# A change to a kernel

A Trainium2 kernel in raw Bass. Each change is traced through the code before it is run; then its result is given, and at the end why.

## The inputs

The reference program's inputs, by name, type and shape:

~~~text
x: float32 [4, 512, 512]
ctx_2048: float32 [4, 512, 512]
g_xattn: float32 [2]
g_ffn: float32 [2]
L0_xattn_w: float32 [512]
L0_xattn_u: float32 [512]
L0_ffn_w1: float32 [2048, 512]
L0_ffn_w2: float32 [2048, 512]
L0_ffn_w3: float32 [512, 2048]
L1_xattn_wq: float32 [512, 512]
L1_xattn_bq: float32 [512]
L1_xattn_wkv: float32 [1024, 512]
L1_xattn_bkv: float32 [1024]
L1_xattn_wp: float32 [512, 512]
L1_xattn_bp: float32 [512]
L1_ffn_gamma: float32 [512]
L1_ffn_W: float32 [512, 512]
~~~

## The kernel

This version passes the check below. Parts that the changes do not touch are left out, as marked.

~~~python
from contextlib import ExitStack
import concourse.bass as bass
from concourse import mybir
F32 = mybir.dt.float32
F16 = mybir.dt.float16
ALU = mybir.AluOpType
ACT = mybir.ActivationFunctionType
AX = mybir.AxisListType
P = 128
BATCH, SEQ, D = 4, 512, 512
TOK = BATCH * SEQ // P
TB = SEQ // P
DB = D // P
FF = 2048
FB = FF // P
FC = FF // 512
GS = 64
NG = 512 // GS
# ... lines 19 to 21 left out
RND = 12582912.0
# ... lines 23 to 25 left out
def up_to(eng, sem, value):
    if isinstance(value, int) and value <= 0:
        return
    eng.wait_ge(sem, value)
# ... lines 30 to 32 left out
    def link(self, ins):
        ins.then_inc(self.sem, 1)
        self.n += 1
        self.eng.wait_ge(self.sem, self.base + self.n)
    def turn(self, per_turn, k):
        self.before, self.per_turn = self.base + self.n, per_turn
# ... lines 39 to 42 left out
def flamingo_kernel(nc, x, ctx_2048, g_xattn, g_ffn, w, u, w1, w2, w3, wq, bq, wkv, bkv, wp, bp, gamma, wl, out):
    stack = ExitStack()
    with stack:
# ... lines 46 to 58 left out
        X = sb("X", [P, TOK, D], F32)
# ... lines 60 to 66 left out
        bp_all = sb("bp_all", [P, D], F32)
# ... lines 68 to 78 left out
        SA, C2, EPSH, C3, WS, LSC, TMPS = (ffs[:, n:n + 1] for n in range(8, 15))
# ... lines 80 to 100 left out
        def part(count, dt, pat=None, **kw):
            n16 = count * (2 if dt == F32 else 1)
            a = B[:, used[0]:used[0] + n16]
            used[0] += n16
            assert used[0] <= NB, used[0]
            if dt == F32:
                a = a.bitcast(F32)
            return a.rearrange(pat, **kw) if pat else a
# ... lines 109 to 115 left out
        wst = [part(3 * 512, F32, "p (w d) -> p w d", w=3) for _ in range(2)]
# ... lines 117 to 119 left out
        ER, FT, EV, SUMW, SUMV, IOTA, UE0, UEV = (T32[:, n, :] for n in range(2, 10))
        UE = [UE0, part(512, F32)]
        YT = part(512, F32)
        JUNK = part(512, F32)
        KF = part(512, F32)
        KHL = [part(2 * 512, F16, "p (h s) -> p h s", h=2) for _ in range(2)]
        VO = [part(512, F32) for _ in range(2)]
        ints = [XN[:, 0:2, :].rearrange("p t d -> p (t d)").bitcast(F16).rearrange("p (k d) -> p k d", k=DB),
                XN[:, 2:4, :].rearrange("p t d -> p (t d)").bitcast(F16).rearrange("p (k d) -> p k d", k=DB),
                CH]
        wl_raw = VT
        used[0] = 0
        PXN, PT, PD = part(512, F32), part(512, F32), part(512, F32)
# ... lines 133 to 139 stand in the diff
        HT = [part(1024, F16, "p (n t) -> p n t", t=P) for _ in range(FC)]
        gsm = part(64, F32, "p (n g) -> p n g", g=NG)
        at = used[0]
        KS = A[:, 0:8192].rearrange("p (h s) -> p h s", h=HEADS)
        QS = A[:, 8192:16384].rearrange("p (h s) -> p h s", h=HEADS)
        PR = [A[:, 16384 + 1024 * n:16384 + 1024 * (n + 1)].bitcast(F32) for n in range(8)]
        QALL = part(2 * DB * TOK * P, F16, "p (h k s) -> p h k s", h=2, k=DB)
        LX, LI = part(D, F32), part(D, F16)
        LT = part(D, F16, "p (k t) -> p k t", k=DB)
        SXB, DIAG = part(P, F32), part(P, F32)
        QF, QB = part(D, F32, "p (k t) -> p k t", k=DB), part(D, F32, "p (k t) -> p k t", k=DB)
        QM, QSC, QR = part(4, F32), part(4, F32), part(4, F32)
        VB = part(TB * D, F32, "p (t d) -> p t d", t=TB)
# ... lines 153 to 159 left out
        OM, OSC, OR, OST = (part(TOK, F32) for _ in range(4))
        used[0] = 0
        OALL = part(TOK * D, F32, "p (t d) -> p t d", t=TOK)
        ACC = [part(SEQ, F32) for _ in range(HG)]
# ... lines 164 to 173 left out
        bank = [stack.enter_context(nc.psum_tensor(f"bank{n}", [P, 512], F32)) for n in range(8)]
# ... lines 175 to 179 left out
        dve_step, act_step, pool_step = sem("dve_step"), sem("act_step"), sem("pool_step")
# ... lines 181 to 197 left out
        a_ps, b_ps, silu_done, h_done, t_done, u_done = sem("a_ps"), sem("b_ps"), sem("silu_done"), sem("h_done"), sem("t_done"), sem("u_done")
        d_done, hi_done, lo_done = sem("d_done"), sem("hi_done"), sem("lo_done")
        hT_in, xT_in = [sem(f"hT_in{j}") for j in range(FC)], [sem(f"xT_in{a}") for a in range(2)]
        down_ps, down_read, ff_done = sem("down_ps"), sem("down_read"), sem("ff_done")
        area_free = sem("area_free")
        st3, rstd3, qs3, rnd3, li3, diag3 = sem("st3"), sem("rstd3"), sem("qs3"), sem("rnd3"), sem("li3"), sem("diag3")
# ... lines 204 to 208 left out
        acc_done, sum_ps, x_biased = sem("acc_done"), sem("sum_ps"), sem("x_biased")
# ... lines 210 to 236 left out
        def there(u):
            return not isinstance(u, int) or u >= 0
# ... lines 239 to 246 left out
        def _(sp):
            for to, frm in ((vrows[0:4, :], by_block(w)), (vrows[4:8, :], by_block(u)), (vrows[8:12, :], by_block(bq)),
                            (vrows[12:16, :], by_block(bkv[0:D])),
                            (TG[:, 0:2], on_all(g_xattn, 2)), (TG[:, 2:4], on_all(g_ffn, 2)),
                            (bv_all[:, :], on_all(bkv[D:2 * D], D)), (bp_all[:, :], on_all(bp, D)),
# ... lines 252 to 254 left out
            sp.dma_start(X[:, 0:TB, :], x_rows[:, 0:TB, :]).then_inc(x_in[0], 16)
# ... lines 256 to 259 left out
            for b in range(1, BATCH):
                sp.dma_start(X[:, TB * b:TB * b + TB, :], x_rows[:, TB * b:TB * b + TB, :]).then_inc(x_in[b], 16)
# ... lines 262 to 298 left out
            def turn_x(i, a):
                sp.wait_ge(xhi, i + 1)
                sp.wait_ge(xlo, i + 1)
                up_to(sp, b_ps, FC * (i - 1))
                sp.dma_start_transpose(XQT[a], PHL.rearrange("p h d -> p (h d)")).then_inc(xT_in[a], 16)
            def turn_h(i, j):
                sp.wait_ge(hi_done, FC * i + j + 1)
                sp.wait_ge(lo_done, FC * i + j + 1)
                up_to(sp, down_ps, FC * i + j - 3)
# ... lines 308 to 310 left out
            for i in range(TOK):
                for j in range(FC):
# ... lines 313 to 315 left out
            sp.wait_ge(b_ps, FC * TOK)
            def load_kv(b, g, first):
                if not first:
# ... lines 319 to 325 left out
            def load_q(b, g):
# ... lines 327 to 329 left out
                for slot, part_ in ((0, 0), (1, 1), (2, 0)):
                    for j in range(HG):
                        sp.dma_start(QS[DH * slot:DH * slot + DH, HG * g + j, :],
                                     QALL[DH * j:DH * j + DH, part_, g, bass.ds(b * SEQ, SEQ)]
# ... lines 334 to 342 left out
            def feed(b, first, last):
                for g in range(DB):
                    at_b, at_g = (b, DB - 1) if g == 0 else (b + 1, g - 1)
                    if not (first and g == 0 or last and g > 0):
# ... lines 347 to 351 left out
            def store(s, live):
                if live(s - LAG):
                    u = s - LAG
                    sp.wait_ge(z_added, u + 1)
                    sp.dma_start(out_rows[:, bass.ds(u * 2, 2), :], X[:, bass.ds(u * 2, 2), :]).then_inc(out_done, 16)
# ... lines 357 to 359 left out
        def _(pool):
# ... lines 361 to 372 left out
            for b in range(BATCH):
                cols = slice(TB * b, TB * b + TB)
                pool.wait_ge(stats_ready, b + 1)
                step.link(nc.gpsimd.tensor_scalar(rs[:, cols], mv[:, cols, 1], 1.0, LN_EPS, ALU.mult, ALU.add))
                step.link(nc.gpsimd.tensor_tensor(rs[:, cols], rs[:, cols], half[:, cols], ALU.pow))
                step.link(nc.gpsimd.tensor_tensor(shift[:, cols], mv[:, cols, 0], rs[:, cols], ALU.mult))
                nc.gpsimd.tensor_scalar(shift[:, cols], shift[:, cols], -1.0, 0.0, ALU.mult, ALU.add).then_inc(rstd_ready, 1)
            pool.wait_ge(vec_act, 2)
            def low_context(b, k):
# ... lines 382 to 386 left out
                nc.gpsimd.tensor_tensor(CL[:, k, :], VT[:, k, :], CH[:, k, :], ALU.subtract).then_inc(ctx_lo, 1)
# ... lines 388 to 398 left out
            def mix(b, first, last):
                for k in range(DB):
# ... lines 401 to 415 left out
                    nc.gpsimd.tensor_tensor(KHL[k % 2][:, 1, :], KF, KHL[k % 2][:, 0, :],
                                            ALU.subtract).then_inc(key_lo, 1)
# ... lines 418 to 427 left out
            def prep(i):
                pool.wait_ge(st2, i + 1)
                step.link(nc.gpsimd.tensor_tensor(rs1[:, 0:1], mv1[:, 0, 1:2], eps[:, 0:1], ALU.add))
                step.link(nc.gpsimd.tensor_tensor(rs1[:, 0:1], rs1[:, 0:1], half[:, 0:1], ALU.pow))
                step.link(nc.gpsimd.tensor_tensor(nm1[:, 0:1], mv1[:, 0, 0:1], rs1[:, 0:1], ALU.mult))
                nc.gpsimd.tensor_tensor(sh1[:, 0:1], held[:, 1:2], nm1[:, 0:1], ALU.subtract).then_inc(rstd2, 1)
            def prep_lo(i):
                pool.wait_ge(xhl, i + 1)
                pool.wait_ge(xhi, i + 1)
                nc.gpsimd.tensor_tensor(PHL[:, 1, :], PD, PHL[:, 0, :], ALU.subtract).then_inc(xlo, 1)
            def lo_part(i, j):
                c = FC * i + j
                pool.wait_ge(d_done, c + 1)
                pool.wait_ge(hi_done, c + 1)
                up_to(pool, hT_in[j], i * 16)
                nc.gpsimd.tensor_tensor(HLb[j][:, 1, :], Db[j % 2], HLb[j][:, 0, :], ALU.subtract).then_inc(lo_done, 1)
            def q_rstd(u):
                pool.wait_ge(st3, u + 1)
                step.link(nc.gpsimd.tensor_tensor(rs1[:, 1:2], mv1[:, 1, 1:2], eps[:, 0:1], ALU.add))
                step.link(nc.gpsimd.tensor_tensor(rs1[:, 1:2], rs1[:, 1:2], half[:, 0:1], ALU.pow))
                step.link(nc.gpsimd.tensor_tensor(nm1[:, 1:2], mv1[:, 1, 0:1], rs1[:, 1:2], ALU.mult))
                nc.gpsimd.tensor_tensor(sh1[:, 1:2], held[:, 1:2], nm1[:, 1:2], ALU.subtract).then_inc(rstd3, 1)
            def q_diag(u):
# ... lines 451 to 460 stand in the diff
                cols = bass.ds(u * P, P)
                nc.gpsimd.tensor_tensor(QALL[:, 1, :, cols], QB, QALL[:, 0, :, cols], ALU.subtract).then_inc(q_lo, 1)
            prep(0)
            prep(1)
            prep_lo(0)
            def tiles(k, last):
                for a in range(2):
# ... lines 468 to 486 stand in the diff
                step.turn(12, k - 2)
# ... lines 488 to 507 stand in the diff
                    for t in (1, 2):
                        for j in range(HG):
                            pool.wait_ge(exp_done, n * 16 + HG * t + j + 1)
                            if t == 1:
                                up_to(pool, sum_ps, n)
                            else:
# ... lines 514 to 520 stand in the diff
                    nc.gpsimd.tensor_tensor(FR, FV, half[:, 0:2], ALU.pow).then_inc(f_ready, 1)
                if live(s - 1):
                    u = s - 1
                    pool.wait_ge(ro_ready, u + 1)
                    on_both = lambda v: v[:, :].rearrange("p (a d) -> p a d", a=1).to_broadcast([P, 2, D])
                    nc.gpsimd.tensor_tensor(RO, RO, on_both(swp_all), ALU.mult).then_inc(ro_scaled, 1)
                    pool.wait_ge(ro_scaled, u + 1)
                    nc.gpsimd.tensor_tensor(held[:, 0:1], held[:, 1:2], held[:, 1:2], ALU.add)
                    rows = X[:, bass.ds(u * 2, 2), :]
                    nc.gpsimd.tensor_tensor(rows, rows, RO, ALU.add).then_inc(x3_ready, 1)
            pipeline(pool, out_step)
        @block.scalar
        def _(act):
            step = Chain(act, act_step)
            act.wait_ge(wkv_in, 16)
            nc.scalar.activation(wkv_hi, wkv_raw, ACT.Copy, scale=WUP).then_inc(wkv_hi_done, 1)
# ... lines 537 to 558 left out
            def normed(b):
                act.wait_ge(rstd_ready, BATCH)
                up_to(act, kT_ps, DB * b)
                for t in range(TB):
                    i = b * TB + t
                    last_ = nc.scalar.activation(XN[:, t, :], X[:, bass.ds(i, 1), :].rearrange("p a d -> p (a d)"),
                                                 ACT.Identity, bias=shift[:, bass.ds(i, 1)], scale=rs[:, bass.ds(i, 1)])
# ... lines 566 to 572 left out
            def weights_out(b, k):
                s = b * DB + k
                act.wait_ge(wT_ps, s + 1)
                rows = bass.ds(s * P, P)
                nc.scalar.copy(W1T[:, :, rows], bank16[4][:, 0:512].rearrange("p (k r) -> p k r", k=DB))
                nc.scalar.copy(W2T[:, :, rows], bank16[4][:, 512:1024].rearrange("p (k r) -> p k r", k=DB))
                nc.scalar.copy(W3T[:, DB * k:DB * k + DB, bass.ds(b * P, P)],
                               bank16[5][:, 0:512].rearrange("p (k r) -> p k r", k=DB)).then_inc(wT_out, 1)
            def mix(b, first, last):
                for k in range(DB):
# ... lines 583 to 591 left out
                    if not (first and k == 0):
# ... lines 593 to 595 left out
                    nc.scalar.activation(KF, bank[6][:, :], ACT.Identity, bias=BK[:, k:k + 1],
# ... lines 597 to 608 left out
                    for n in range(3):
                        ins = nc.scalar.activation(JUNK, wst[k % 2][:, n, :], ACT.Abs,
                                                   accum_out=absw[:, n, bass.ds(s, 1)])
# ... lines 612 to 627 left out
            row = lambda i: X[:, bass.ds(i, 1), :].rearrange("p a d -> p (a d)")
            def prep_norm(i):
                act.wait_ge(rstd2, i + 1)
                up_to(act, xt_done, i)
                nc.scalar.activation(PXN, row(i), ACT.Identity, bias=sh1[:, 0:1], scale=rs1[:, 0:1]).then_inc(pxn_done, 1)
            def prep_round(i):
                act.wait_ge(xt_done, i + 1)
                nc.scalar.activation(PT, PT, ACT.Copy, bias=RND).then_inc(xu_done, 1)
            def prep_hi(i):
                act.wait_ge(xhl, i + 1)
                nc.scalar.copy(PHL[:, 0, :], PD).then_inc(xhi, 1)
            def silu(c, q):
                act.wait_ge(a_ps, c + 1)
                up_to(act, h_done, c - 1)
# ... lines 642 to 648 stand in the diff
                nc.scalar.copy(HLb[j][:, 0, :], Db[j % 2]).then_inc(hi_done, 1)
            def q_norm(u):
                act.wait_ge(rstd3, u + 1)
                up_to(act, li3, u)
                nc.scalar.activation(LX, row(u), ACT.Identity, bias=sh1[:, 1:2], scale=rs1[:, 1:2]).then_inc(lx_done, 1)
            def q_round(u):
                act.wait_ge(qs3, u + 1)
                nc.scalar.activation(LX, LX, ACT.Copy, bias=RND, scale=QR[:, 0:1]).then_inc(rnd3, 1)
            def q_operands(u):
                act.wait_ge(sx_ps, u + 1)
                up_to(act, qp_ps, u)
                up_to(act, qf_ready, u)
                nc.scalar.copy(LT.rearrange("p k t -> p (k t)"), bank16[4][:, 0:D])
                nc.scalar.copy(SXB, bank[4][:, D // 2:D // 2 + P]).then_inc(lt_out, 1)
            def q_bias(u):
                act.wait_ge(qf_ready, u + 1)
                up_to(act, q_lo, u)
                for k in range(DB):
                    last_ = nc.scalar.activation(QB[:, k, :], QF[:, k, :], ACT.Identity, bias=BQ[:, k:k + 1],
                                                 scale=SWQP[:, k:k + 1])
                last_.then_inc(qb_ready, 1)
                act.wait_ge(qb_ready, u + 1)
                nc.scalar.copy(QALL[:, 0, :, bass.ds(u * P, P)], QB).then_inc(q_hi, 1)
            prep_norm(0)
# ... lines 673 to 718 stand in the diff
            def c_out(b, g):
                n = b * DB + g
                act.wait_ge(c_ps, n + 1)
                up_to(act, c_in, n * 32)
                nc.scalar.copy(CT[0:8, :], bank16[4][0:8, 0:512]).then_inc(ct_ready, 1)
            def ot_out(b, g):
                n = b * DB + g
                act.wait_ge(pv_tile, n * TB + TB)
                up_to(act, o_ps, n)
                nc.scalar.copy(OT, bank[6][:, :]).then_inc(ot_ready, 1)
            def attend(b, first, last):
                for g in range(DB):
                    n = b * DB + g
                    for t in range(TB):
                        if t == 0 and not (first and g == 0):
# ... lines 734 to 748 left out
            def out_step(s, live):
                if live(s):
                    for t in range(2):
                        row = OALL[:, bass.ds(s * 2 + t, 1), :].rearrange("p a d -> p (a d)")
                        last = nc.scalar.activation(row, row, ACT.Copy, bias=RND, scale=OR[:, bass.ds(s * 2 + t, 1)])
                    last.then_inc(o_rounded, 1)
                if live(s - 1):
                    act.wait_ge(w_ps, s)
                    up_to(act, x3_ready, s - 1)
                    for t in range(2):
                        last = nc.scalar.activation(RO[:, t, :], bank[t][:, :], ACT.Copy,
                                                    scale=OST[:, bass.ds((s - 1) * 2 + t, 1)])
# ... lines 761 to 769 left out
                if live(s - 2):
                    act.wait_ge(zs_ready, s - 1)
                    for t in range(2):
                        last = nc.scalar.activation(Z[:, t, :], Z[:, t, :], ACT.Copy, bias=RND, scale=ZR[:, t:t + 1])
# ... lines 774 to 777 left out
        def _(pe):
# ... lines 779 to 782 left out
            for g, (src, _, n) in enumerate(T_GROUPS):
# ... lines 784 to 793 left out
                rows = src.rearrange("p (t k d) -> p t k d", k=DB, d=P)
                for t in range(2):
                    for k in range(DB):
                        last = turn(bank16[g % 4][:, (DB * t + k) * P:(DB * t + k + 1) * P], rows[:, 2 * n + t, k, :],
# ... lines 798 to 835 left out
            def mix(b, first, last):
                for k in range(DB):
# ... lines 838 to 842 left out
                    if k == 0 and not first:
# ... lines 844 to 867 left out
                            last_ = turn(bank16[4 + q // 8][:, q % 8 * P:q % 8 * P + P], wsg[:, n, j * P:j * P + P],
                                         id16[:, :])
                    last_.then_inc(wT_ps, 1)
            context_turn(0)
            key_turn(0, 0)
            batches(pe, mix)
            y_turn(DB * BATCH - 1)
            pe.wait_ge(means_in, 1)
            mm(bank[7][:, 0:3], ones[:, :], PART[:, 0:3], start=True, stop=True).then_inc(means_ps, 1)
            pe.wait_ge(ff_scales, 1)
            def up(i, j, k, a, c):
                if j == 0:
                    x_turned(pe, k, a)
# ... lines 881 to 889 stand in the diff
                    last.then_inc(ready, 1)
            def down(i, j, q):
                pe.wait_ge(hT_in[j], (i + 1) * 16)
                if j == 0:
                    up_to(pe, down_read, i - 1)
                for m in range(2 * DB):
                    last = mm(bank[5 + q][:, :], HT[j][:, m, :], W3T[:, DB * j + m % DB, :],
                              start=(j == 0 and m == 0), stop=(j == FC - 1 and m == 2 * DB - 1))
                last.then_inc(down_ps, 1)
            def q_turn(u):
                pe.wait_ge(li3, u + 1)
                up_to(pe, lt_out, u)
                for k in range(DB):
                    turn(bank16[4][:, k * P:k * P + P], LI[:, k * P:k * P + P], id16[:, :])
                pe.wait_ge(diag3, u + 1)
                mm(bank[4][:, D // 2:D // 2 + P], ones[:, :], DIAG, start=True, stop=True).then_inc(sx_ps, 1)
            def q_project(u):
                pe.wait_ge(lt_out, u + 1)
                up_to(pe, qf_ready, u)
                for k in range(DB):
                    for j in range(DB):
                        last_ = mm(bank[7][:, k * P:k * P + P], WQT[:, j, k * P:k * P + P], LT[:, j, :],
                                   start=(j == 0), stop=(j == DB - 1))
                last_.then_inc(qp_ps, 1)
            def tiles(k, first, last):
                for a in range(2):
# ... lines 916 to 925 stand in the diff
            tiles(1, False, False)
# ... lines 927 to 941 stand in the diff
                if n == 0:
                    pe.wait_ge(kv_in[g], b * 64 + 64)
                    pe.wait_ge(q_in[g], b * 192 + 192)
                up_to(pe, row_max, (b * DB + g) * 16 + n - 1)
                mm(bank[n % 2][:, :], QS[0:96, HG * g + j, t * P:t * P + P], KS[0:96, HG * g + j, :],
                   start=True, stop=True).then_inc(row_ps, 1)
            def c_turn(b, g):
                n = b * DB + g
                pe.wait_ge(c_parts, n + 1)
                up_to(pe, den_ready, n - 1)
                for t in range(TB):
                    last_ = turn(bank16[4][0:8, t * P:t * P + P], NHL[:, t, :, :].rearrange("p h j -> p (h j)"), id16[:, :])
# ... lines 954 to 997 left out
            def attend(b, first, last):
                for g in range(DB):
                    opening, closing = first and g == 0, last and g == DB - 1
                    n = 0
                    for t in range(TB):
                        j = 0
                        for what in ORDER[t].split():
                            if what == "r":
                                if not closing:
                                    rows(*following(b, g), n)
# ... lines 1008 to 1019 left out
            pe.wait_ge(down_read, TOK)
            pe.wait_ge(h_done, FC * TOK)
            pe.wait_ge(qf_ready, TOK)
            for n in range(16):
                rows(0, 0, n)
# ... lines 1025 to 1066 left out
        def _(dve):
            step = Chain(dve, dve_step)
            link = step.link
            ts, tt, stt = nc.vector.tensor_scalar, nc.vector.tensor_tensor, nc.vector.scalar_tensor_tensor
            reduce, recip = nc.vector.tensor_reduce, nc.vector.reciprocal
# ... lines 1072 to 1075 left out
            link(tt(UP, U_, NWP, ALU.subtract))
# ... lines 1077 to 1079 left out
            def stats(i):
                nc.vector.bn_stats(st[:, bass.ds(i, 1), :], X[:, bass.ds(i, 1), :])
            dve.wait_ge(wkv_hi_done, 1)
            stt(wkv_lo, wkv_raw, WUP, wkv_hi, ALU.mult, ALU.subtract).then_inc(wkv_lo_done, 1)
            for b in range(1):
                dve.wait_ge(x_in[b], 16)
                for t in range(TB):
                    last = nc.vector.bn_stats(st[:, TB * b + t, :], X[:, TB * b + t, :])
# ... lines 1088 to 1097 left out
            reduce(ABSM[:, 0:4], wq_raw, AX.X, ALU.max, apply_absolute_value=True)
            link(reduce(ABSM[:, 4:8], wp_raw, AX.X, ALU.max, apply_absolute_value=True))
            link(ts(SWQP, ABSM, 1.0 / 127.0, 1e-8, ALU.mult, ALU.max))
            link(recip(RWQP, SWQP))
            for n, raw in enumerate((wq_raw, wp_raw)):
                for k in range(DB):
                    last = ts(raw[:, k, :], raw[:, k, :], RWQP[:, 4 * n + k:4 * n + k + 1], RND, ALU.mult, ALU.add)
                link(last)
                ts(ints[n], raw, RND, 127.0, ALU.subtract, ALU.min).then_inc(ints_done, 1)
# ... lines 1107 to 1109 left out
            link(ts(LSC, bank[6][:, 0:1], 1.0 / (D * D), 1e-5, ALU.mult, ALU.add))
            link(recip(WS, LSC))
            dve.wait_ge(wl_sum, 1)
            link(ts(wl_raw, wl_raw, WS, RND, ALU.mult, ALU.add))
            link(ts(wl_raw, wl_raw, RND, -1.0, ALU.subtract, ALU.max))
# ... lines 1115 to 1120 left out
            for b in range(1, BATCH):
                dve.wait_ge(x_in[b], 16)
                for t in range(TB):
                    last = nc.vector.bn_stats(st[:, TB * b + t, :], X[:, TB * b + t, :])
# ... lines 1125 to 1134 left out
            def residual(b, k):
                dve.wait_ge(yT_ps, b * DB + k + 1)
                rows = X[:, bass.ds(b * TB, TB), k * P:k * P + P]
                stt(rows, bank[3][:, :].rearrange("p (t c) -> p t c", t=TB), TG[:, 0:1], rows,
                    ALU.mult, ALU.add).then_inc(mixed, 1)
            def mix(b, first, last):
                for k in range(DB):
# ... lines 1142 to 1145 left out
                    tt(EV, E[k % 2], VT[:, k, :], ALU.mult).then_inc(ev_ready, 1)
                    nc.vector.tensor_tensor_scan(SUMW, DEC[:, k:k + 1].to_broadcast([P, SEQ]), E[k % 2], 0.0,
                                                 ALU.mult, ALU.add)
                    dve.wait_ge(ev_ready, s + 1)
                    nc.vector.tensor_tensor_scan(SUMV, DEC[:, k:k + 1].to_broadcast([P, SEQ]), EV, 0.0,
                                                 ALU.mult, ALU.add).then_inc(scans_done, 1)
                    dve.wait_ge(scans_done, s + 1)
                    dve.wait_ge(ue_ready, s + 1)
                    stt(UE[k % 2][:, 1:SEQ], SUMW[:, 0:SEQ - 1], US[:, k:k + 1], UE[k % 2][:, 1:SEQ], ALU.mult, ALU.add)
                    dve.wait_ge(uev_ready, s + 1)
                    stt(UEV[:, 1:SEQ], SUMV[:, 0:SEQ - 1], US[:, k:k + 1], UEV[:, 1:SEQ], ALU.mult, ALU.add)
# ... lines 1157 to 1159 left out
                    if not (first and k == 0):
                        residual(*preceding(b, k))
# ... lines 1162 to 1166 left out
                    stt(VO[k % 2], bank[7][:, :], 1.0 / WUP, bv_all[:, :], ALU.mult, ALU.add).then_inc(val_sb, 1)
# ... lines 1168 to 1173 left out
            residual(BATCH - 1, DB - 1)
            link(tt(bp_all[:, :], bp_all[:, :], TG[:, 1:2].to_broadcast([P, D]), ALU.mult))
            dve.wait_ge(abs_done, DB * BATCH)
            reduce(PART[:, 0:3], absw[:, :, :], AX.X, ALU.add).then_inc(means_in, 1)
            dve.wait_ge(means_ps, 1)
            link(ts(MEAN[:, 0:3], bank[7][:, 0:3], 1.0 / (FF * D), 1e-30, ALU.mult, ALU.max))
            link(tt(C3, MEAN[:, 0:1], MEAN[:, 1:2], ALU.mult))
# ... lines 1181 to 1183 left out
            link(tt(C3, TMPS, MEAN[:, 2:3], ALU.mult))
            link(tt(C3, C3, TG[:, 2:3], ALU.mult))
            link(ts(TMPS, MEAN[:, 0:1], 8.0 * XUP, None, ALU.mult))
            link(recip(C2, TMPS))
# ... lines 1188 to 1195 left out
            ts(TMPS, MEAN[:, 0:1], 1.0, None, ALU.mult).then_inc(ff_scales, 1)
            dve.wait_ge(ff_scales, 1)
            grouped = lambda a: a.rearrange("p (g e) -> p g e", g=NG)
            spread = lambda n: gsm[:, n, :].rearrange("p (g e) -> p g e", e=1).to_broadcast([P, NG, GS])
            def prep_stats(i):
                nc.vector.memset(held[:, 3:4], 0.0)
                link(nc.vector.bn_stats(st1[:, 0, :], X[:, bass.ds(i, 1), :].rearrange("p a d -> p (a d)")))
                nc.vector.memset(held[:, 2:3], 0.0)
                nc.vector.bn_aggr(mv1[:, 0, :], st1[:, 0, :]).then_inc(st2, 1)
            def prep_max(i):
                dve.wait_ge(pxn_done, i + 1)
                link(reduce(gsm[:, 4, :], grouped(PXN), AX.X, ALU.max, apply_absolute_value=True))
# ... lines 1208 to 1231 stand in the diff
                else:
                    dve.wait_ge(down_ps, (i + 1) * FC)
# ... lines 1234 to 1239 stand in the diff
                nc.vector.bn_aggr(mv1[:, 1, :], st1[:, 1, :]).then_inc(st3, 1)
            def q_max(u):
                dve.wait_ge(lx_done, u + 1)
                up_to(dve, diag3, u)
                link(reduce(QM[:, 0:1], LX, AX.X, ALU.max, apply_absolute_value=True))
                link(ts(QSC[:, 0:1], QM[:, 0:1], 1.0 / 127.0, 1e-8, ALU.mult, ALU.max))
                recip(QR[:, 0:1], QSC[:, 0:1]).then_inc(qs3, 1)
            def q_ints(u):
                dve.wait_ge(rnd3, u + 1)
                up_to(dve, sx_ps, u)
                ts(LI, LX, RND, 127.0, ALU.subtract, ALU.min).then_inc(li3, 1)
            def q_full(u):
                dve.wait_ge(qp_ps, u + 1)
                up_to(dve, q_hi, u)
                tt(QF, bank[7][:, :].rearrange("p (k t) -> p k t", k=DB),
# ... lines 1255 to 1289 stand in the diff
                step.turn(38, k - 2)
# ... lines 1291 to 1311 stand in the diff
            def maxima(b, g, n):
                r = (b * DB + g) * 16 + n
                j, t = n // TB, n % TB
                dve.wait_ge(row_ps, r + 1)
                reduce(NMX[:, t, j:j + 1], bank[n % 2][:, :], AX.X, ALU.max, negate=True).then_inc(row_max, 1)
            def max_parts(b, g):
                dve.wait_ge(row_max, (b * DB + g) * 16 + 16)
                up_to(dve, c_ps, b * DB + g)
                link(nc.vector.tensor_copy(NHL[:, :, 0, :], NMX))
                tt(NHL[:, :, 1, :], NMX, NHL[:, :, 0, :], ALU.subtract).then_inc(c_parts, 1)
            def sums_out(b, g):
                n = b * DB + g
                dve.wait_ge(sum_ps, n + 1)
# ... lines 1325 to 1331 left out
            def normalize(b, g):
# ... lines 1333 to 1335 left out
                tt(OALL[:, bass.ds(b * TB, TB), g * P:g * P + P].rearrange("p t (j e) -> p t j e", j=HG),
# ... lines 1337 to 1339 left out
            def attend(b, first, last):
                for g in range(DB):
                    opening, closing = first and g == 0, last and g == DB - 1
# ... lines 1343 to 1353 left out
                    if not first:
# ... lines 1355 to 1357 left out
                        reduce(OM[:, bass.ds(i, 1)], OALL[:, bass.ds(i, 1), :], AX.X, ALU.max, apply_absolute_value=True)
# ... lines 1359 to 1371 left out
            link(reduce(OM[:, TOK - TB:TOK], OALL[:, TOK - TB:TOK, :], AX.X, ALU.max, apply_absolute_value=True))
# ... lines 1373 to 1375 left out
            pair = lambda a, u: a[:, bass.ds(u * 2, 2), :]
            row = lambda u, t: flat(X[:, bass.ds(u * 2 + t, 1), :])
            def o_ints(u):
                dve.wait_ge(o_rounded, u + 1)
                up_to(dve, oi_ps, u)
                ts(OI, pair(OALL, u), RND, 127.0, ALU.subtract, ALU.min).then_inc(oi_ready, 1)
            def z_stats(u):
# ... lines 1383 to 1391 left out
                ts(FV, mv1[:, 0:2, 1], 1.0 + 1e-6, 1e-6 * LN_EPS, ALU.mult, ALU.add).then_inc(st4, 1)
            def z_scales(u):
                dve.wait_ge(f_ready, u + 1)
                up_to(dve, zi_ready, u)
                for t in range(2):
                    last_ = stt(Z[:, t, :], row(u, t), mv1[:, t, 0:1], gam_all[:, :], ALU.subtract, ALU.mult)
                link(last_)
                link(reduce(ZM, Z, AX.X, ALU.max, apply_absolute_value=True))
                link(tt(ZAM, ZM, FR, ALU.mult))
                link(ts(ZAM, ZAM, 1e-5, None, ALU.add))
                link(recip(ZR, ZAM))
                stt(ZR, ZR, 127.0, FR, ALU.mult, ALU.mult).then_inc(zs_ready, 1)
            def z_ints(u):
                dve.wait_ge(z_rounded, u + 1)
                up_to(dve, zi_ps, u)
                ts(ZI, Z, RND, 127.0, ALU.subtract, ALU.min).then_inc(zi_ready, 1)
            def z_add(u):
                dve.wait_ge(z_ps, u + 1)
                for t in range(2):
                    last_ = stt(row(u, t), bank[2 + t][:, :], ZSC[:, t:t + 1], row(u, t), ALU.mult, ALU.add)
# ... lines 1412 to 1452 left out
~~~

## The check

Each version is built for the chip and then run in the instruction-level simulator with its race detector on. The run must end, and the outputs must be finite and agree with the reference within bounds. A version can fail by a data race, a semaphore race, a deadlock, NaN or inf, wrong values, a read of memory that it has not written, or a refusal by the build. The simulator fills memory that was never written with NaN and refuses most reads of bytes that still belong to an earlier tile. The race detector takes semaphore waits and drains, with what follows from them, as order. Queue order serves between TensorE's matmuls and transposes, except in the row-tile case below; on another engine it does not order a compute instruction's write after an earlier compute instruction's read, whatever the distance. It also counts as data races, when nothing orders them, two engines on one PSUM bank and 32-partition quadrant, reads included; two matmuls from different row tiles of one tiling mode into one bank and quadrant; and two Pool instructions in which different Q7 cores both read or both write the same 16 partitions, the cores being counted from each operand's start partition. A wait on an engine's compute instruction covers its earlier compute instructions. Most reads of SBUF or PSUM bytes last written under another tensor's name are refused, padding included.

## Change 1, to the kernel above

~~~diff
--- before.py
+++ after.py
@@ -133,7 +133,6 @@
         PHL = part(1024, F16, "p (h d) -> p h d", h=2)
         XQT = [part(1024, F16, "p (n t) -> p n t", t=P) for _ in range(2)]
         SAb = [part(512, F32) for _ in range(2)]
-        Hb = [part(512, F32) for _ in range(2)]
         Tb = [part(512, F32) for _ in range(2)]
         Db = [part(512, F32) for _ in range(2)]
         HLb = [part(1024, F16, "p (h d) -> p h d", h=2) for _ in range(FC)]
@@ -451,10 +450,6 @@
                 pool.wait_ge(qs3, u + 1)
                 up_to(pool, sx_ps, u)
                 nc.gpsimd.tensor_tensor(DIAG, id32[:, :], QSC[:, 0:1].to_broadcast([P, P]), ALU.mult).then_inc(diag3, 1)
-            def x_bias(u):
-                pool.wait_ge(qs3, u + 1)
-                rows = X[:, bass.ds(u, 1), :].rearrange("p a d -> p (a d)")
-                nc.gpsimd.tensor_tensor(rows, rows, bp_all[:, :], ALU.add).then_inc(x_biased, 1)
             def q_low(u):
                 pool.wait_ge(q_hi, u + 1)
                 nc.gpsimd.tensor_tensor(held[:, 0:1], held[:, 1:2], held[:, 1:2], ALU.add)
@@ -468,19 +463,17 @@
                     i = 2 * k + a
                     for j in range(FC):
                         if j == 0 and there(i - 3):
-                            x_bias(i - 3)
-                        if j == 0 and there(i - 2):
-                            q_rstd(i - 2)
+                            q_diag(i - 3)
                         if j == 1 and not (last and a == 1):
                             x_turned(pool, k, a)
                             prep_lo(i + 1)
                         if j == 1 and not last:
                             prep(i + 2)
-                        if j == 3 and there(i - 2):
-                            q_diag(i - 2)
+                        if j == 2 and there(i - 2):
+                            q_rstd(i - 2)
+                        if j == 2 and there(i - 4):
+                            q_low(i - 4)
                         lo_part(i, j)
-                        if j == 3 and there(i - 3):
-                            q_low(i - 3)
             tiles(0, False)
             tiles(1, False)
             with pool.Fori(2, TOK // 2 - 1) as k:
@@ -488,20 +481,18 @@
                 tiles(k, False)
             step.turns_over(TOK // 2 - 3)
             tiles(TOK // 2 - 1, True)
+            q_diag(TOK - 3)
             q_rstd(TOK - 2)
-            x_bias(TOK - 3)
-            q_low(TOK - 3)
+            q_low(TOK - 4)
             q_diag(TOK - 2)
             q_rstd(TOK - 1)
-            x_bias(TOK - 2)
+            q_low(TOK - 3)
+            q_diag(TOK - 1)
             q_low(TOK - 2)
-            q_diag(TOK - 1)
-            x_bias(TOK - 1)
             q_low(TOK - 1)
             pool.wait_ge(q_lo, TOK)
             nc.gpsimd.memset(KS[96:98, :, :], 1.0).then_inc(ks_ones, 1)
             pool.wait_ge(ks_ones, 1)
-            pool.wait_ge(x_biased, TOK)
             def add_weights(b, first, last):
                 for g in range(DB):
                     n = b * DB + g
@@ -514,7 +505,10 @@
                                 pool.wait_ge(acc_done, n * 8 + j + 1)
                             nc.gpsimd.tensor_tensor(ACC[j], PR[j] if t == 1 else ACC[j], PR[(HG * t + j) % 8],
                                                     ALU.add).then_inc(acc_done, 1)
+                    rows = X[:, bass.ds(n, 1), :].rearrange("p a d -> p (a d)")
+                    nc.gpsimd.tensor_tensor(rows, rows, bp_all[:, :], ALU.add).then_inc(x_biased, 1)
             batches(pool, add_weights)
+            pool.wait_ge(x_biased, TOK)
             def out_step(s, live):
                 if live(s - 2):
                     pool.wait_ge(st4, s - 1)
@@ -642,7 +636,8 @@
                 nc.scalar.activation(SAb[q], bank[q][:, :], ACT.Silu, scale=SA).then_inc(silu_done, 1)
             def round_up(c, q):
                 act.wait_ge(t_done, c + 1)
-                nc.scalar.activation(Tb[q], Tb[q], ACT.Copy, bias=RND).then_inc(u_done, 1)
+                act.wait_ge(silu_done, c + 1)
+                nc.scalar.activation(bank[q][:, :], Tb[q], ACT.Copy, bias=RND).then_inc(u_done, 1)
             def high(i, j):
                 act.wait_ge(d_done, FC * i + j + 1)
                 up_to(act, hT_in[j], i * 16)
@@ -673,46 +668,47 @@
             prep_round(0)
             prep_hi(0)
             prep_norm(1)
-            def tiles(k, first, last):
+            silu(0, 0)
+            def tiles(k, last):
                 for a in range(2):
                     i = 2 * k + a
                     more = not (last and a == 1)
                     for j in range(FC):
                         c = FC * i + j
-                        n = FC * a + j
-                        silu(c, j % 2)
+                        if j == 0 and there(i - 3):
+                            q_round(i - 3)
                         if more and j == 0:
                             prep_round(i + 1)
                         if more and j == 1:
                             x_turned(act, k, a)
                             prep_hi(i + 1)
-                        if j == 3 and there(i - 2):
-                            q_round(i - 2)
-                        if not (first and n < 1):
-                            high(*((i, j - 1) if j else (i - 1, FC - 1)))
-                        round_up(c, j % 2)
-                        if j == 1 and there(i - 3):
-                            q_operands(i - 3)
-                        if j == 1 and there(i - 2):
-                            q_norm(i - 2)
+                        if j == 1 and there(i - 4):
+                            q_bias(i - 4)
                         if j == 2 and not last:
                             prep_norm(i + 2)
+                        if j == 3 and there(i - 2):
+                            q_norm(i - 2)
                         if j == 3 and there(i - 3):
-                            q_bias(i - 3)
-            tiles(0, True, False)
-            tiles(1, False, False)
+                            q_operands(i - 3)
+                        round_up(c, j % 2)
+                        if more or j < FC - 1:
+                            silu(c + 1, (j + 1) % 2)
+                        high(i, j)
+            tiles(0, False)
+            tiles(1, False)
             with act.Fori(2, TOK // 2 - 1) as k:
-                tiles(k, False, False)
-            tiles(TOK // 2 - 1, False, True)
-            high(TOK - 1, FC - 1)
+                tiles(k, False)
+            tiles(TOK // 2 - 1, True)
+            q_round(TOK - 3)
+            q_bias(TOK - 4)
+            q_norm(TOK - 2)
             q_operands(TOK - 3)
-            q_norm(TOK - 2)
+            q_round(TOK - 2)
+            q_norm(TOK - 1)
             q_bias(TOK - 3)
-            q_round(TOK - 2)
             q_operands(TOK - 2)
-            q_norm(TOK - 1)
+            q_round(TOK - 1)
             q_bias(TOK - 2)
-            q_round(TOK - 1)
             q_operands(TOK - 1)
             q_bias(TOK - 1)
             act.wait_ge(area_free, 1)
@@ -881,9 +877,9 @@
                 q = j % 2
                 for n, (wt, ready) in enumerate(((W1T, a_ps), (W2T, b_ps))):
                     if n == 0:
-                        up_to(pe, silu_done, c - 1)
+                        up_to(pe, d_done, c - 1)
                     else:
-                        up_to(pe, h_done, c - 1)
+                        up_to(pe, t_done, c - 1)
                     for m in range(2 * DB):
                         last = mm(bank[2 * n + q][:, :], XQT[a][:, m, :], wt[:, m % DB, j * 512:j * 512 + 512],
                                   start=(m == 0), stop=(m == 2 * DB - 1))
@@ -916,10 +912,10 @@
                     i = 2 * k + a
                     for j in range(FC):
                         up(i, j, k, a, FC * i + j)
-                        if j == 1 and there(i - 3):
+                        if j == 0 and there(i - 4):
+                            q_project(i - 4)
+                        if j == 2 and there(i - 3):
                             q_turn(i - 3)
-                        if j == 2 and there(i - 3):
-                            q_project(i - 3)
                         if not (first and a == 0):
                             down(i - 1, j, 1 - a)
             tiles(0, True, False)
@@ -927,15 +923,17 @@
             with pe.Fori(2, TOK // 2 - 1) as k:
                 tiles(k, False, False)
             tiles(TOK // 2 - 1, False, True)
+            q_project(TOK - 4)
             down(TOK - 1, 0, 1)
+            down(TOK - 1, 1, 1)
             q_turn(TOK - 3)
-            down(TOK - 1, 1, 1)
+            down(TOK - 1, 2, 1)
+            down(TOK - 1, 3, 1)
             q_project(TOK - 3)
-            for j in range(2, FC):
-                down(TOK - 1, j, 1)
-            for u in (TOK - 2, TOK - 1):
-                q_turn(u)
-                q_project(u)
+            q_turn(TOK - 2)
+            q_project(TOK - 2)
+            q_turn(TOK - 1)
+            q_project(TOK - 1)
             pe.wait_ge(area_free, 1)
             def rows(b, g, n):
                 j, t = n // TB, n % TB
@@ -1208,24 +1206,27 @@
                 link(ts(gsm[:, 5, :], gsm[:, 4, :], 1.0 / 127.0, LN_EPS / 127.0, ALU.mult, ALU.max))
                 link(recip(gsm[:, 6, :], gsm[:, 5, :]))
                 ts(gsm[:, 7, :], gsm[:, 5, :], XUP, None, ALU.mult)
+            def prep_quant(i):
                 tt(grouped(PT), grouped(PXN), spread(6), ALU.mult).then_inc(xt_done, 1)
             def prep_scaled(i):
                 dve.wait_ge(xu_done, i + 1)
                 up_to(dve, xlo, i)
                 stt(grouped(PD), grouped(PT), RND, spread(7), ALU.subtract, ALU.mult).then_inc(xhl, 1)
             def hidden(c, q):
+                H = bank[2 + q][:, :]
                 dve.wait_ge(b_ps, c + 1)
                 dve.wait_ge(silu_done, c + 1)
-                stt(Hb[q], bank[2 + q][:, :], C2, SAb[q], ALU.mult, ALU.mult).then_inc(h_done, 1)
+                up_to(dve, d_done, c)
+                stt(H, H, C2, SAb[q], ALU.mult, ALU.mult).then_inc(h_done, 1)
                 dve.wait_ge(h_done, c + 1)
-                link(reduce(gsm[:, 0, :], grouped(Hb[q]), AX.X, ALU.max, apply_absolute_value=True))
+                link(reduce(gsm[:, 0, :], grouped(H), AX.X, ALU.max, apply_absolute_value=True))
                 link(ts(gsm[:, 1, :], gsm[:, 0, :], 1.0 / 127.0, EPSH, ALU.mult, ALU.max))
                 link(recip(gsm[:, 2, :], gsm[:, 1, :]))
-                tt(grouped(Tb[q]), grouped(Hb[q]), spread(2), ALU.mult).then_inc(t_done, 1)
+                tt(grouped(Tb[q]), grouped(H), spread(2), ALU.mult).then_inc(t_done, 1)
             def scaled(c, q):
                 dve.wait_ge(u_done, c + 1)
                 up_to(dve, lo_done, c - 1)
-                stt(grouped(Db[q]), grouped(Tb[q]), RND, spread(1), ALU.subtract, ALU.mult).then_inc(d_done, 1)
+                stt(grouped(Db[q]), grouped(bank[q][:, :]), RND, spread(1), ALU.subtract, ALU.mult).then_inc(d_done, 1)
             def residual(i, q):
                 if isinstance(i, int):
                     dve.wait_ge(down_ps, FC * (i + 1))
@@ -1234,6 +1235,7 @@
                 rows = X[:, bass.ds(i, 1), :].rearrange("p a d -> p (a d)")
                 stt(rows, bank[5 + q][:, :], C3, rows, ALU.mult, ALU.add).then_inc(down_read, 1)
             def q_stats(u):
+                dve.wait_ge(down_read, u + 1)
                 nc.vector.memset(held[:, 3:4], 0.0)
                 link(nc.vector.bn_stats(st1[:, 1, :], X[:, bass.ds(u, 1), :].rearrange("p a d -> p (a d)")))
                 nc.vector.memset(held[:, 2:3], 0.0)
@@ -1255,35 +1257,36 @@
                    SXB.rearrange("p (a t) -> p a t", a=1).to_broadcast([P, DB, P]), ALU.mult).then_inc(qf_ready, 1)
             prep_stats(0)
             prep_max(0)
+            prep_quant(0)
             prep_stats(1)
             prep_scaled(0)
             prep_max(1)
+            prep_quant(1)
             def tiles(k, first, last):
                 for a in range(2):
                     i = 2 * k + a
                     for j in range(FC):
                         c = FC * i + j
-                        n = FC * a + j
-                        if j == 0 and not first:
-                            residual(i - 2, a)
-                        if not (first and n < 1):
-                            scaled(c - 1, (j + 1) % 2)
-                            dve.wait_ge(d_done, c)
                         hidden(c, j % 2)
                         if j == 0 and not (last and a == 1):
                             prep_scaled(i + 1)
-                        if j == 0 and there(i - 2):
+                        if j == 1 and not first:
+                            residual(i - 2, a)
+                        if j == 3 and not last:
+                            prep_quant(i + 2)
+                        scaled(c, j % 2)
+                        if j == 0 and not last:
+                            prep_stats(i + 2)
+                        if j == 0 and there(i - 3):
+                            q_ints(i - 3)
+                        if j == 0 and there(i - 4):
+                            q_full(i - 4)
+                        if j == 1 and there(i - 2):
                             q_stats(i - 2)
-                        if j == 1 and not last:
-                            prep_stats(i + 2)
-                        if j == 2 and there(i - 3):
-                            q_full(i - 3)
-                        if j == 2 and there(i - 2):
-                            q_max(i - 2)
-                        if j == 3 and not last:
+                        if j == 2 and not last:
                             prep_max(i + 2)
                         if j == 3 and there(i - 2):
-                            q_ints(i - 2)
+                            q_max(i - 2)
             tiles(0, True, False)
             tiles(1, False, False)
             with dve.Fori(2, TOK // 2 - 1) as k:
@@ -1291,21 +1294,19 @@
                 tiles(k, False, False)
             step.turns_over(TOK // 2 - 3)
             tiles(TOK // 2 - 1, False, True)
-            C = FC * TOK
-            scaled(C - 1, 1)
             residual(TOK - 2, 0)
-            dve.wait_ge(down_read, TOK - 1)
             q_stats(TOK - 2)
+            q_ints(TOK - 3)
+            q_full(TOK - 4)
+            q_max(TOK - 2)
+            residual(TOK - 1, 1)
+            q_stats(TOK - 1)
             q_full(TOK - 3)
-            q_max(TOK - 2)
             q_ints(TOK - 2)
-            residual(TOK - 1, 1)
-            dve.wait_ge(down_read, TOK)
-            q_stats(TOK - 1)
             link(ts(LSC, LSC, 1.0 / 127.0, None, ALU.mult))
             ts(LSC, LSC, TG[:, 3:4], None, ALU.mult).then_inc(area_free, 1)
+            q_max(TOK - 1)
             q_full(TOK - 2)
-            q_max(TOK - 1)
             q_ints(TOK - 1)
             q_full(TOK - 1)
             flat = lambda a: a.rearrange("p a d -> p (a d)")
~~~

### Trace

1. Diff, in order.
- Hb (two F32 parts, 2048 halfwords of B) goes.
- Pool: x_bias leaves the FF tiles. q_diag moves to i-3 at j 0, q_rstd to j 2, q_low to i-4 at j 2, and the tail is redone. The row add moves into add_weights, one row per n.
- ACT: round_up writes bank[q]; silu runs one c ahead; high(i, j) runs in its own step; the q stages move.
- PE: bank q now waits d_done, bank 2+q waits t_done. q_project moves to i-4, q_turn to j 2.
- DVE: hidden works in place in bank[2+q]; scaled reads bank[q] and runs in the same step; prep_quant is split off; residual moves to j 1; q_stats gains a down_read wait; the tail is redone.

2. Layout. New B offsets in halfwords: PXN/PT/PD 3072, PHL 4096, XQT 6144, SAb 8192, Tb 10240, Db 12288, HLb 16384, HT 20480, gsm 20608. So `at` = 20608 and QALL starts there. OALL takes 16384 and ACC, with HG = 4 (DB groups over 16 heads), another 4096, ending at 20480. That is 128 below QALL, so live queries are untouched. What lines 164 to 173 place is left out. ACC now lies exactly over HT; Pool writes it only after exp_done, which follows row matmuls queued behind the last down on PE. No printed overlap is live.

3. Bank q, c = 0, 1, 2. PE writes bank 0 and signals a_ps 1; silu(0) reads; round_up(0) waits t_done 1 and `act.wait_ge(silu_done, c + 1)`, then overwrites bank 0; scaled(0) waits u_done 1. up for c = 2 waits d_done 1, meaning scaled(0) is done, which implies u_done and silu_done. At c = 63 it waits d_done 62, scaled(61). Reader, writer and matmul are strictly ordered.

4. Bank 2+q. Does PE overwrite H during the reduce or tt? c = 2 waits t_done 1, set by the last reader of H(0). The in-place stt waits b_ps; the reduce follows `dve.wait_ge(h_done, c + 1)`. Operand legality: each stt or tt has one PSUM tensor input, the other (SAb, gsm spread) being in SBUF, and PSUM writes are fp32. ACT writing fp32 to PSUM is also allowed by the Trainium skill's PSUM page. The next matmul has start=True, so engine-written data is replaced.

5. SBUF reuse. SAb: silu(c+1) waits h_done c, so hidden(c-1) has read that slot. Tb and gsm 1, 2: hidden(c) waits d_done c, which implies u_done c and t_done c, so round_up(c-2), scaled(c-1) and the prior tt are finished. Db: scaled(c) waits lo_done c-1, and lo_part waited for hi_done. The removed `dve.wait_ge(d_done, c)` survives as up_to inside hidden.

6. prep split. gsm 6 is written by a linked recip at j 2 and read at j 3. gsm 7 is last read by prep_scaled(i+1) at j 0, with h_done waits before prep_max(i+2). PT: prep_quant(i+2) comes after prep_scaled(i+1), which waited xu_done, and later h_done waits cover its read. PXN: prep_norm(i+2) waits xt_done i+2, set by prep_quant(i+1) a tile earlier; prep_norm(1) needs xt_done 1 from prep_quant(0). prep_stats at j 0: the shared rs1 and sh1 were read by prep_norm(i+1), and DVE had waited pxn_done i+2 in prep_max(i+1). These closures hold in tile 0 as well.

7. Can silu(c+1) before high(i, j) lock? At j = 3 it needs up(i+1, 0), hence turn_x(i+1), whose place on SP is in unprinted lines. The old ACT also queued silu(i+1, 0) before high(i, 3), so the dependency has not become stricter. up for c+1 needs d_done c only, and down(i-1, j) needs transposes of tile i-1, whose highs are already issued.

8. q schedule for row u. q_stats, q_rstd, q_norm, q_max in tile u+2 at j 1, 2, 3, 3; q_round, q_ints, q_diag in u+3 at j 0; q_turn j 2; q_operands j 3; q_project and q_full in u+4 at j 0; q_bias j 1; q_low j 2. Each wait names a stage placed earlier, or placed on its producer ahead of the dependent round_up or scaled. QR: q_max(u) follows q_ints(u-1), which waited rnd3. LX: q_norm waits li3 u. rs1 and sh1 column 1: q_stats(u) follows q_max(u-1), which waited lx_done. held column 0 in consecutive q_low: q_bias waits q_lo u before raising q_hi, ordering the two writes.

9. Fori at k = 2: i = 4 gives i-4 = 0, q_project(0) with lt_out 1 from tile 3. At k = 1, i = 3 starts q_round(0) and q_diag(0); i-4 is skipped. Link counts: DVE per tile 12 + 1 + 1 + 3 + 2 = 19, twice is 38. Pool 3 + 3 = 6 per tile, 12. Both match step.turn.

10. Tail, i = 15 done: q_project, q_full, q_bias, q_low reached 11; q_ints, q_round, q_diag, q_turn, q_operands 12; q_stats, q_rstd, q_norm, q_max 13. Every remaining index appears once per engine. Is there a cycle? ACT q_norm(15) needs li3 15, from q_ints(14), behind q_full(13), which needs qp_ps 14 and q_hi 13; q_project(13) needs lt_out 14, already issued by ACT, and q_bias(12) precedes. It also needs rstd3 16, via residual(15) and down_ps 64. q_operands(14) needs q_turn(14) with diag3 15, on Pool before q_rstd(15). q_operands(15) needs q_ints(15) and q_diag(15), which need q_round(15) and q_max(15), both earlier. The tail drains.

11. residual(i-2) at j 1 waits (i-1)*4 downs, finished by PE in tile i-1. down(i-1, 0) waits down_read i-2, from tile i-1. q_stats(u) waits down_read u+1, set just before it. Entering attention, rows into banks 0 and 1 wait `down_read, TOK`; residual(15) is queued after scaled(63), and a wait on it covers that PSUM read.

12. Row bias. n = 0..15 covers all TOK rows, after q_lo 16, so each row's norm and residual are done. Pool waits x_biased 16 before out_step, and each row gets the same bp_all once. bp_all is its own tensor.

13. Weighing. The riskiest new access is ACT's round_up into bank[q], among PE, ACT and DVE users; it is closed by the silu_done wait and PE's `up_to(pe, d_done, c - 1)`. The residual risk is the unseen use of `at` and of SP's order. A clean run is forecast.

Verdict before the run: it passes the check (chance of passing: 83 in 100).

### Result

The version passed the check. It also gave the right result on a Trainium2 chip.

## Why change 1 passed

A near version failed with a data race:

~~~text
RaceCondition: Single-core race (core 0)
READ(X) without proper synchronization with prior op WRITE(X) which is DVE instruction #347, but this READ is only synchronized with DVE instructions through #346.
Prior Instruction I-9177 : DVE TensorScalarPtr wait:S[down_ps]>=4 out=[dt.float32@X_set:[[8192, 128], [1, 512]]] in=[dt.float32@bank5_set:[[512, 128], [1, 512]], dt.float32@ffs_set+11:[[16, 128], [1, 1]], dt.float32@X_set:[[8192, 128], [1, 512]]] op0=AluOpType.mult reverse0=False op1=AluOpType.add reverse1=False apply_transpose=False is_tensor_scalar_addr=False is_scalar_tensor_tensor=True is_tensor_tensor_scan=False negate_second_output=False  update:S[down_read]++1
[cut]
~~~

From that version to this one:

~~~diff
--- before.py
+++ after.py
@@ -1236,4 +1236,5 @@
                 stt(rows, bank[5 + q][:, :], C3, rows, ALU.mult, ALU.add).then_inc(down_read, 1)
             def q_stats(u):
+                dve.wait_ge(down_read, u + 1)
                 nc.vector.memset(held[:, 3:4], 0.0)
                 link(nc.vector.bn_stats(st1[:, 1, :], X[:, bass.ds(u, 1), :].rearrange("p a d -> p (a d)")))
@@ -1272,6 +1273,4 @@
                         if j == 1 and not first:
                             residual(i - 2, a)
-                        if j == 2 and there(i - 4):
-                            q_full(i - 4)
                         if j == 3 and not last:
                             prep_quant(i + 2)
@@ -1281,4 +1280,6 @@
                         if j == 0 and there(i - 3):
                             q_ints(i - 3)
+                        if j == 0 and there(i - 4):
+                            q_full(i - 4)
                         if j == 1 and there(i - 2):
                             q_stats(i - 2)
@@ -1295,5 +1296,4 @@
             tiles(TOK // 2 - 1, False, True)
             residual(TOK - 2, 0)
-            dve.wait_ge(down_read, TOK - 1)
             q_stats(TOK - 2)
             q_ints(TOK - 3)
@@ -1301,5 +1301,4 @@
             q_max(TOK - 2)
             residual(TOK - 1, 1)
-            dve.wait_ge(down_read, TOK)
             q_stats(TOK - 1)
             q_full(TOK - 3)
~~~

The place that could most easily break is X between two DVE instructions. `residual(i - 2, a)` now runs at j 1, after `hidden`. Only `scaled(c, j % 2)` stands between it and `q_stats(i - 2)`, whose `bn_stats` reads the same row. The `u_done` wait in `scaled` reaches back to the `t_done` increment, issued before `residual`, so it does not cover that write.

The line that holds it is `dve.wait_ge(down_read, u + 1)` at the head of `q_stats`. For u = 0 it waits for 1, which `residual(0, 0)` raises.

The near version lacked this line in the loop. Its message names the writer: DVE #347, `wait:S[down_ps]>=4`, bank5, `update:S[down_read]++1`, which is `residual(0, 0)` in tile 2. The reader is likely the `bn_stats` of `q_stats(0)`, ordered only through #346, likely the last `tt` of `hidden(9)`. The near version's tail had explicit waits for `TOK - 1` and `TOK`; these moved into `q_stats`. The diff also moves `q_full(i - 4)` from j 2 to j 0; it does not touch X and does not run in tile 2, so it has no part in this fault.

In the kernel before the change, `residual` came before `scaled(c - 1, ...)` and `dve.wait_ge(d_done, c)`, and that wait covered it. The deciding rule is from the message and the check. The Trainium skill's VectorE page agrees that a DRAIN does not make a same-engine read after a write safe.

The trace in hindsight. The forecast was right. Step 11 decided it: "q_stats(u) waits down_read u+1, set just before it". It did not say that nothing else covers the write, and step 13 ranked `round_up` into `bank[q]` as the riskiest access instead; that access is closed too.

Step 7 is false in "needs d_done c only": `up` for c+1 also waits t_done c before its second product. This adds no cycle, since `scaled(c - 1)` follows `hidden(c - 1)`. The recounts stand: 20608 for `at`, links 38 and 12, tail indices 11, 12 and 13.

Step 2 rested on left-out lines for the use of `at`, and step 7 for the place of `turn_x`. The simulator pass settles both for the simulator; the chip's right result is a separate observation.

To carry over. When a DVE write is moved later in a software-pipelined step, look for a wait between it and the next DVE read of the same bytes that covers the write itself; a wait met by an instruction issued before it does not.
